# A change to a kernel

A Trainium2 kernel in raw Bass. Each change is traced through the code before it is run; then its result is given, and at the end why.

## The inputs

From the reference program:

~~~python
kernel_name = 'mk_gps_d1_gnn_r32_6f88d7'
~~~

The reference program's inputs, by name, type and shape:

~~~text
x: float32 [625, 256]
src: int32 [20625]
dst: int32 [20625]
edge_attr_64: float32 [20625, 64]
L0_gnn_Wn: float32 [3, 256, 256]
L0_gnn_bn: float32 [3, 256]
L0_gnn_We: float32 [3, 64, 256]
L0_gnn_be: float32 [3, 256]
L0_gnn_Wc: float32 [3, 512, 256]
L0_gnn_bc: float32 [3, 256]
L0_gnn_gamma: float32 [3, 256]
L0_gnn_beta: float32 [3, 256]
L0_mix_t: float32 [4]
L0_mix_w_qkv: float32 [256, 384]
L0_mix_mem_kv: float32 [2, 4, 32, 4]
L0_mix_w_out: float32 [128, 256]
L0_mix_b_out: float32 [256]
L0_mix_g_out: float32 [256]
L0_mix_g_pre: float32 [256]
L0_ffn_w1s: float32 [255, 256]
L0_ffn_b1s: float32 [255]
L0_ffn_w2s: float32 [255, 256, 256]
L0_ffn_b2s: float32 [255, 256]
~~~

## The kernel

This version passes the check below. Parts that the changes do not touch are left out, as marked.

~~~python
import numpy as np
import concourse.bass as bass
from concourse import mybir
from contextlib import ExitStack
F32 = mybir.dt.float32
BF16 = mybir.dt.bfloat16
F16 = mybir.dt.float16
I32 = mybir.dt.int32
ALU = mybir.AluOpType
ACT = mybir.ActivationFunctionType
AX = mybir.AxisListType
N = 625
D = 256
TP = 128
NT = 5
R = NT * TP
LAST = N - 4 * TP
DE = 64
EC = DE + 3
EP = 125
EB = 2 * EP
NB = 83
EG = 6
NG = -(-NB // EG)
HR = 6
ED = 3
WX = 22
JX = WX * NT
BD = 512 // NT
E_TAIL = 6 * 512 + (N - 6 * BD) * NT
NL = 3
H, DH, MEM = 4, 32, 4
HID = H * DH
LEVELS = 8
NODES = 2 ** LEVELS - 1
LEAVES = 2 ** (LEVELS - 1)
WIN = 64
NW = 10
RING = 68
PAIRS = RING // 2
EARLY = 25
NS = 16
HEAD = 8
NLHS = 5
SUM_BANKS = (0, 1, 2, 3, 5, 6)
NSEC = 4
RU = 12
EPS_LN = 1e-5
EPS_NORM = 1e-12
SORTED = range(1, LEVELS)
ORDER = (6, 3, 1, 4, 7, 2, 5)
PLACE = {l: t for t, l in enumerate(ORDER)}
FIXED = {l: [n for n in range(2 ** l) if n < HEAD or n % 2] for l in SORTED}
MOVED = {l: 2 ** l - len(FIXED[l]) for l in SORTED}
UNITS = {l: MOVED[l] + NW - 1 for l in SORTED}
BASE = {l: sum(UNITS[m] for m in ORDER[:PLACE[l]]) for l in SORTED}
BASE2 = {l: sum(len(FIXED[m]) for m in ORDER[:PLACE[l]]) for l in SORTED}
PAIR0 = {l: sum(2 ** (m - 1) for m in ORDER[:PLACE[l]]) for l in SORTED}
U = sum(UNITS.values())
U2 = sum(len(f) for f in FIXED.values())
COLS = {l: slice(BASE[l], BASE[l] + UNITS[l]) for l in SORTED}
HALF = ((0, 512), (512, R))
LG_AT = ((5, 0), (5, NODES), (6, 0), (6, NODES), (7, 0))
B2_AT = tuple([(1, k) for k in range(2, 9)] + [(2, k) for k in range(4, 7)])
UPPER = [(l, k) for l in ORDER for k in range(UNITS[l]) if k < len(FIXED[l]) or (l, k) in B2_AT]
UP = {lk: n for n, lk in enumerate(UPPER)}
UP_FIXED = [UP[l, k] for l in ORDER for k in range(len(FIXED[l]))]
Z2_AT = ((4, 0), (7, 0), (5, 0), (4, D), (7, D))
TOP_V = (NW - 1) * WIN * 1025
TOP_PE = (RING - 1) * 4096 + (NW - 1) * D
class Chain:
    def __init__(self, eng, sem):
        self.eng, self.sem, self.n = eng, sem, 0
    def __call__(self, ins):
        ins.then_inc(self.sem, 1)
        self.n += 1
    def wait(self):
        self.eng.wait_ge(self.sem, self.n)
STEP_E = round(EB * N / ((NB - 0.5) * EB) * 2 ** 13)
SHIFT_E = 16
BASE_E = STEP_E // 2 - (WX - 1) * 2 ** 12 + SHIFT_E * 2 ** 13
def first_column(b):
    return max(0, min(N - WX, (b * STEP_E + BASE_E >> 13) - SHIFT_E))
def pieces(c0, c1, step):
    cuts = [c0] + [c for c in range(step, N, step) if c0 < c < c1] + [c1]
    return list(zip(cuts[:-1], cuts[1:]))
def rows(i):
    return TP if i < NT - 1 else LAST
def graph_layer(nc, x, src, dst, edge, Wn, bn, We, be, Wc, bc, gamma, beta, w_qkv, mem_kv, w_out, b_out, g_out,
                g_pre, w1s, b1s, w2s, b2s, out):
    ctx = ExitStack()
    with ctx:
        def sem(name):
            return ctx.enter_context(nc.semaphore(name))
        def sb(name, shape, dt=F32):
            return ctx.enter_context(nc.sbuf_tensor(name, shape, dt))
        def part(region, at, p, *dims):
            n = int(np.prod(dims))
            names = "abcd"[:len(dims)]
            flat = region[0:p, at:at + n]
            if len(dims) == 1:
                return flat
            return flat.rearrange(f"p ({' '.join(names)}) -> p {' '.join(names)}", **dict(zip(names, dims)))
        def part16(region, at, p, dt, *dims):
            n = int(np.prod(dims))
            names = "abcd"[:len(dims)]
            flat = region[0:p, at:at + n // 2].bitcast(dt)
            if len(dims) == 1:
                return flat
            return flat.rearrange(f"p ({' '.join(names)}) -> p {' '.join(names)}", **dict(zip(names, dims)))
# ... lines 111 to 119 left out
        w_root = sb("w_root", [128, 2, D])
# ... lines 121 to 123 left out
        zeros_b = sb("zeros_b", [128, 512], BF16)
# ... lines 125 to 168 left out
        hT = part(reg_w, 3072, 128, 2, R)
# ... lines 170 to 205 left out
        AT = part(reg_q, 0, 128, NT, R)
# ... lines 207 to 211 left out
        ET = part(reg_q, 7680, EC, R)
# ... lines 213 to 216 left out
        path = part16(reg_q, 3840, 128, BF16, NT, 256)
        leafb = path[:, :, LEAVES:2 * LEAVES]
        gw = part(reg_q, 2560, 128, NT, 256)
        side = part16(reg_q, 5120, 128, BF16, NT, 256, 2)
        onpath = part(reg_q, 5720, 128, NT, 256)
# ... lines 222 to 246 left out
        ps = ctx.enter_context(nc.psum_tensor("ps", [128, 8, 512], F32))
        ps_flat = ps[:, :, :].rearrange("p b c -> p (b c)")
        lg_pairs = ps[:, 5:7, 0:2 * NODES].rearrange("p b (t n) -> p b t n", t=2)
# ... lines 250 to 258 left out
        v_chain, s_chain, g_chain = sem("v_chain"), sem("s_chain"), sem("g_chain")
        x_pad, made = sem("x_pad"), sem("made")
        MADE = {n: i + 1 for i, n in enumerate((
# ... lines 262 to 271 left out
        P_ATT = {n: i + 1 for i, n in enumerate(("mkv", "kT", "kmax", "context", "sums", "qT", "values"))}
# ... lines 273 to 279 left out
        AT_V = {b: n + 1 for n, b in enumerate((0, 2, 4, 6))}
        AT_S = {b: n + 1 for n, b in enumerate((1, 3, 5))}
# ... lines 282 to 285 left out
        p_lg, v_side, s_abs, s_gw, path_ready, g_gw, p_root, s_root, g_acc = (sem(n) for n in (
            "p_lg", "v_side", "s_abs", "s_gw", "path_ready", "g_gw", "p_root", "s_root", "g_acc"))
        p_cnt, v_cnt, p_pre, v_pre, p_rk, v_rank, v_Pm, p_gwT, s_gwT = (sem(n) for n in (
            "p_cnt", "v_cnt", "p_pre", "v_pre", "p_rk", "v_rank", "v_Pm", "p_gwT", "s_gwT"))
        colp_ready, tabs_u, pool_tabs, below_ready = (sem(n) for n in ("colp_ready", "tabs_u", "pool_tabs", "below_ready"))
        TABS = {n: i + 1 for i, n in enumerate(("steps", "nodes", "addresses"))}
# ... lines 292 to 296 left out
        def loads_of(p):
            return (in_ring[p % NS], 16 * (p // NS + 1))
        def level_of(p):
            return [l for l in ORDER if PAIR0[l] <= p][-1]
        def last_step(p):
            l = level_of(p)
            if MOVED[l] == 0:
                return BASE[l] + UNITS[l]
            return BASE[l] + max(p - PAIR0[l] + 6, HEAD + 1)
        def blocks(g):
            return range(g * EG, min((g + 1) * EG, NB))
        def registers(ap, engine, top):
            _, values = nc.values_load_multi_w_load_instructions(
                ap, engines=[engine], min_val=0, max_val=top,
                skip_runtime_bounds_check_because="tables of columns that are clamped where they are made")
            return values
        def within(value, top):
            return nc.s_assert_within(value, 0, top,
                                      skip_runtime_bounds_check_because="fields of packed tables, clamped where they are made")
        block = ctx.enter_context(nc.Block())
        def edge_group(e, g):
            to, sem_ = raw[:, g % ED, :].rearrange("p (b c) -> p b c", b=EG), in_ed[g % ED]
            n = len(blocks(g)) - (g == NG - 1)
            frm = edge[g * EG * EB:(g * EG + n) * EB, :].rearrange("(b p c) f -> p b (c f)", p=EP, c=2)
            e.dma_start(to[0:112, 0:n, :], frm[0:112]).then_inc(sem_, 16)
            e.dma_start(to[112:EP, 0:n, :], frm[112:EP]).then_inc(sem_, 16)
            if g == NG - 1:
                last = edge[(NB - 1) * EB:(NB - 1) * EB + EP, :]
                e.dma_start(to[0:63, n, 0:DE], last[0:EP:2]).then_inc(sem_, 16)
                e.dma_start(to[63:EP, n, 0:DE], last[1:EP:2]).then_inc(sem_, 16)
        def raw_loaded(g):
            return (in_ed[g % ED], 32 * (g // ED + 1) + (32 if g == NG - 1 else 0))
        def at_bank(b):
            d0, d1 = b * BD, min((b + 1) * BD, N)
            return (AT[:, :, d0:d1].rearrange("p t d -> p d t"),
                    ps[:, b, 0:(d1 - d0) * NT].rearrange("p (d t) -> p d t", t=NT))
        @block.sync
        def _(e):
# ... lines 335 to 343 left out
            for j, v in ends:
                e.dma_start(idxi[80:NB - 1, j, :], v[80 * EB:(NB - 1) * EB].rearrange("(g e) -> g e", e=EB)
                            ).then_inc(in_idx, 16)
                for h in range(2):
                    cut = (NB - 1) * EB
                    e.dma_start(idxi[NB - 1:NB, j, h * EP:(h + 1) * EP], v[cut:cut + EP].unsqueeze(0)).then_inc(in_idx, 16)
            for l in range(NL):
                e.dma_start(wn[:, :, l, :], Wn[l].rearrange("(k p) d -> p k d", p=128)).then_inc(in_wn[l], 16)
# ... lines 352 to 361 left out
            e.dma_start(w1[0:112, 1, :], w1s[128:240, :]).then_inc(in_w1s, 16)
            e.dma_start(w1[112:127, 1, :], w1s[240:NODES, :]).then_inc(in_w1s, 16)
            for g in range(NL, NG):
                if g >= ED:
# ... lines 366 to 371 left out
            e.dma_start(b2t[0:112, 1, :], b2s[128:240, :]).then_inc(in_late, 16)
            e.dma_start(b2t[112:127, 1, :], b2s[240:NODES, :]).then_inc(in_late, 16)
            e.dma_start(w_root[:, :, :], w2s[0].rearrange("(k p) d -> p k d", p=128)).then_inc(in_late, 16)
            def pair(p):
                l = level_of(p)
                n0 = 2 ** l - 1 + 2 * (p - PAIR0[l])
                e.dma_start(ring[:, p % PAIRS, :].rearrange("p (n c) -> p n c", n=2),
                            w2s[n0:n0 + 2].rearrange("n (p k) d -> p n (k d)", p=128)
                            ).then_inc(in_ring[p % NS], 16)
            e.wait_ge(edges_end, 1)
            e.wait_ge(s_w1T, 1)
            for p in range((NODES - 1) // 2):
                if p == 23:
                    e.wait_ge(l_y, NT)
                if p == EARLY:
                    e.wait_ge(v_rank, 1)
                    e.wait_ge(x_rest, 4)
                    e.wait_ge(g_gw, 1)
                    e.wait_ge(s_root, NT)
                if p == EARLY + 5:
                    e.wait_ge(colp_ready, 1)
                    e.wait_ge(s_gwT, NT)
                if p == EARLY + 7:
# ... lines 395 to 408 left out
        def _(e):
# ... lines 410 to 425 left out
            c.wait()
            e.affine_select(out=below[:, :], in_=below[:, :], compare_op=ALU.is_gt, fill=0.0, base=0,
                            pattern=[[1, 128]], channel_multiplier=-1).then_inc(made, 1)
            e.iota(row0[:, :], [[0, 1]], base=0, channel_multiplier=1,
# ... lines 430 to 440 left out
            e.memset(ones_b[:, :], 1.0).then_inc(made, 1)
            e.memset(zeros_b[:, :], 0.0).then_inc(made, 1)
            c(e.memset(bd, 0.0))
            c.wait()
# ... lines 445 to 456 left out
            e.iota(ids[:, :, 1], [[TP, NT]], base=0, channel_multiplier=0,
                   allow_small_or_imprecise_dtypes=True).then_inc(made, 1)
            e.tensor_scalar(row65[:, :], row0[:, :], DE + 0.5, None, ALU.is_gt).then_inc(made, 1)
            e.wait_ge(acc_ready, 1)
            c(e.memset(ET[0:DE, N:R], 0.0))
# ... lines 462 to 472 left out
                            pattern=[[3, LEVELS], [0, 128]], channel_multiplier=-1).then_inc(pool_tabs, 1)
            c(e.memset(tab_v[:, :], 0))
            c(e.memset(below_f, 1.0))
            c.wait()
            e.affine_select(out=below_f, in_=below_f, compare_op=ALU.is_gt, fill=0.0, base=0,
                            pattern=[[1, 128]], channel_multiplier=-1).then_inc(below_ready, 1)
            for l in SORTED:
                ins = e.memset(first[:, COLS[l]], float(2 * PAIR0[l] % RING))
                if l < LEVELS - 1:
                    c(ins)
                else:
                    ins.then_inc(pool_tabs, 1)
            e.wait_ge(in_late, 112)
            for i in range(NT):
                e.wait_ge(l_xh, (NL - 1) * NT + i + 1)
                c(e.tensor_tensor(y[:, i, :], xhat[:, i, :], gamma_b[:, :], ALU.mult))
                c.wait()
                e.tensor_tensor(y[:, i, :], y[:, i, :], beta_b[:, :], ALU.add).then_inc(g_y, 1)
            e.wait_ge(x1_ready, NT)
            e.wait_ge(xn_ready, 2 * NT)
            for q, parts in enumerate((slice(0, NT - 1), slice(NT - 1, NT))):
                e.wait_ge(x_cut, q + 1)
                e.tensor_tensor(rest[:, parts, :], xf[:, parts, :], xp[:, 0, parts, :], ALU.subtract).then_inc(x_rest, 1)
            e.wait_ge(path_ready, 1)
            for q, parts in enumerate((slice(0, NT - 1), slice(NT - 1, NT))):
                e.wait_ge(x_cut, q + 3)
                e.wait_ge(x_rest, q + 1)
                e.tensor_tensor(xp[:, 2, parts, :], rest[:, parts, :], xp[:, 1, parts, :], ALU.subtract).then_inc(x_rest, 1)
            e.wait_ge(s_gw, 1)
            e.tensor_tensor(onpath[:, :, 0:NODES], gw[:, :, 0:NODES], path[:, :, 1:NODES + 1], ALU.mult).then_inc(g_gw, 1)
            e.wait_ge(v_Pm, NT)
            for i in range(NT):
                e.wait_ge(s_root, i + 1)
                e.tensor_tensor(acc[:, i, :], acc[:, i, :], root[:, i, :], ALU.add).then_inc(g_acc, 1)
            c(e.memset(acc2, 0.0))
            e.wait_ge(tabs_u, TABS["addresses"])
            c.wait()
            for n, (l, k) in enumerate(UPPER):
                u = BASE[l] + k
                if k < len(FIXED[l]) and k % RU == 0:
                    offs = registers(tab_v[0:1, u:u + min(RU, len(FIXED[l]) - k)], mybir.EngineType.Pool, TOP_V)
                e.wait_ge(cleared, n + 1)
                if n >= 1:
                    e.wait_ge(added, n)
                if k < len(FIXED[l]):
                    to = acc2[:, bass.ds(within(offs[k % RU] >> 10, (NW - 1) * WIN) * (D // 2 // WIN), D // 2)]
                    e.tensor_tensor(to, to, second[:, (BASE2[l] + k) % NSEC, :], ALU.add).then_inc(added, 1)
                else:
                    i, half = divmod(B2_AT.index((l, k)), 2)
                    to = acc[half * WIN:(half + 1) * WIN, i, :]
                    e.tensor_tensor(to, to, consts[half * WIN:(half + 1) * WIN, :], ALU.add).then_inc(added, 1)
            e.wait_ge(tokens, 1)
            e.wait_ge(s_acc, 48)
            for j in range(NT):
                e.wait_ge(os_ready, 4 * (j // 2 + 1))
                e.indirect_dma_start(out[:, :], bass.IndirectOffsetOnAxis(token[:, j:j + 1], 0), os_[:, j, :], None,
                                     bounds_check=N - 1, oob_is_err=False, compute_op=ALU.add).then_inc(s_out, 16)
        @block.scalar
        def _(e):
# ... lines 532 to 538 left out
            def features(g):
                if g == 0:
                    e.wait_ge(made, MADE["er_ones"])
                e.wait_ge(*raw_loaded(g))
                n = 2 * len(blocks(g)) - (g == NG - 1)
                e.copy(er[:, 2 * g * EG:2 * g * EG + n, 0:DE],
                       raw[:, g % ED, 0:n * DE].rearrange("p (n f) -> p n f", f=DE)).then_inc(er_ready, 1)
            def wn_T(l):
                e.wait_ge(p_wnT, l + 1)
                e.copy(WnT[:, l % 2, :, :], ps[:, 5, :].rearrange("p (f k) -> p f k", f=2)).then_inc(s_wnT, 1)
            def raug(l):
                e.wait_ge(p_raug, l + 1)
                e.copy(rhs_aug[0:66, l, :], ps[0:66, 6, 0:D]).then_inc(s_raug, 1)
            def w12(l):
                for k in range(2):
                    e.wait_ge(p_w12, 2 * l + k + 1)
                    e.copy(W12[:, k, l, :], ps[:, 4 + 3 * k, :]).then_inc(s_w12, 1)
            def z2_first(i):
                e.wait_ge(l_z2, i + 1)
                e.copy(z2_0[:, i, :], ps[:, Z2_AT[i][0], Z2_AT[i][1]:Z2_AT[i][1] + D]).then_inc(l_z2e, 1)
# ... lines 559 to 564 left out
            for i in range(NT):
                e.wait_ge(p_xnT, i + 1)
                e.copy(hT[:, :, i * TP:(i + 1) * TP],
                       ps[:, 2 + i % 2, 0:2 * TP].rearrange("p (k t) -> p k t", k=2)).then_inc(s_hT, 1)
            e.wait_ge(p_we, 1)
            e.copy(lhs_e[:, :, :, 0:DE].rearrange("p f l c -> p l f c"),
                   ps[:, 7, 0:NL * 2 * DE].rearrange("p (l f c) -> p l f c", l=NL, f=2)).then_inc(s_we, 1)
            e.wait_ge(s16_ready, 1)
            for i in range(NT):
                e.wait_ge(p_qkv, i + 1)
                e.activation(qkv[:, i, :], ps[:, i % 2, 0:3 * HID], ACT.Copy,
                             scale=small[:, 24 + i:25 + i]).then_inc(s_qkv, 1)
            wn_T(0)
            e.wait_ge(p_idx, 1)
            e.wait_ge(idx_T, 1)
            c(e.copy(idxT[:, :, :, :].rearrange("p j b q -> p j q b"),
                     ps[0:EP, 2, 0:6 * NB].rearrange("p (j q b) -> p j q b", j=3, q=2)))
            e.wait_ge(tabs_e, 1)
            e.copy(baseT[:, :], ps[0:EP, 3, 2 * NB:3 * NB]).then_inc(idx_S, 1)
            raug(0)
            features(0)
            w12(0)
            wn_T(1)
            raug(1)
            e.wait_ge(v_sub, 1)
            e.activation(qkv[:, :, 0:HID], qkv[:, :, 0:HID], ACT.Exp).then_inc(s_exp, 1)
            e.wait_ge(v_sub, 2)
            e.activation(small[0:MEM, 200:200 + HID], small[0:MEM, 200:200 + HID], ACT.Exp).then_inc(s_exp, 1)
            e.wait_ge(v_sub, 3)
            e.activation(qkv[:, :, HID:2 * HID], qkv[:, :, HID:2 * HID], ACT.Exp).then_inc(s_exp, 1)
            features(1)
            w12(1)
            wn_T(2)
            raug(2)
            features(2)
            w12(2)
            features(3)
            e.wait_ge(p_w1T, 1)
            e.copy(w1T[:, :, 0:NODES], ps[:, 5, :].rearrange("p (k n) -> p k n", k=2)[:, :, 0:NODES]).then_inc(s_w1T, 1)
            e.wait_ge(p_att, P_ATT["qT"])
            c(e.copy(qT[:, 0:4 * TP], ps[:, 3, :]))
            e.copy(qT[:, 4 * TP:], ps[:, 6, 0:TP]).then_inc(s_qT, 1)
            for i in range(3):
                z2_first(i)
            features(4)
            for i in range(3, NT):
                z2_first(i)
            for i in range(NT):
                e.wait_ge(v_mo, i + 1)
                e.activation(sq[:, i, :], acc[:, i, :], ACT.Square,
                             accum_out=small[:, 740 + i:741 + i]).then_inc(s_sq, 1)
            e.wait_ge(s_sq, NT)
            e.activation(small[:, 740:740 + NT], small[:, 740:740 + NT], ACT.Sqrt).then_inc(s_sq, 1)
            for g in range(5, NG):
                features(g)
            e.wait_ge(edges_end, 1)
            e.wait_ge(ET_ones, 1)
            e.copy(ET[0:EC, 0:512], ps[0:EC, 7, :]).then_inc(E_main, 1)
            def at_part(b):
                at_to, at_frm = at_bank(b)
                e.copy(at_to, at_frm).then_inc(at_ready_s, 1)
            def c_part(n):
                c0, c1 = HALF[n]
                e.wait_ge(p_c, n + 1)
                e.copy(c_row[:, c0:c1], ps[:, 7, 0:c1 - c0]).then_inc(c_ready, 1)
# ... lines 630 to 634 left out
            for l in range(NL):
# ... lines 636 to 639 left out
                def relu(i):
                    e.wait_ge(l_t, l * NT + i + 1)
                    for k in range(2):
                        ins = e.activation(hT[:, k, i * TP:(i + 1) * TP], ps[:, 5 + i % 3, k * TP:(k + 1) * TP], ACT.Relu,
                                           bias=vecT[:, k, 9 + l:10 + l], scale=vecT[:, k, 6 + l:7 + l])
                        if k == 0:
                            c(ins)
                        else:
                            ins.then_inc(l_hT, 1)
                for i in range(NT):
                    e.wait_ge(l_r, l * NT + i + 1)
                    e.activation(rstd[:, i:i + 1], mv[:, i, 1:2], ACT.Sqrt, bias=epsc[:, i:i + 1]).then_inc(l_sq, 1)
                    if i >= 2 and l < NL - 1:
                        relu(i - 2)
                if l < NL - 1:
                    relu(NT - 2)
                    relu(NT - 1)
            def cut(q, n, frm):
                i0, i1 = (0, NT - 1, NT)[n:n + 2]
                e.copy(xp[:, q, i0:i1, :], frm[:, i0:i1, :]).then_inc(x_cut, 1)
            e.wait_ge(l_r, NL * NT + 1)
            e.activation(rstd[:, 0:NT - 1], rv[:, 1, 0:NT - 1], ACT.Sqrt).then_inc(l_sq, 1)
            def x_T(i):
                e.wait_ge(p_xnT, NT + i + 1)
                e.copy(hT[:, :, i * TP:(i + 1) * TP],
                       ps[:, i, 0:2 * TP].rearrange("p (k t) -> p k t", k=2)).then_inc(s_hT, 1)
            x_T(0)
            x_T(1)
            e.wait_ge(l_r, NL * NT + 2)
            e.activation(rstd[:, NT - 1:NT], rv[:, 1, NT - 1:NT], ACT.Sqrt).then_inc(l_sq, 1)
            x_T(2)
            x_T(3)
            e.wait_ge(xn_ready, 2 * NT - 1)
            cut(0, 0, xf)
            x_T(4)
            c(e.activation(shares[:, 0:1], ones[:, 0:1], ACT.Gelu))
            e.wait_ge(xn_ready, 2 * NT)
            cut(0, 1, xf)
            e.wait_ge(x_rest, 1)
            cut(1, 0, rest)
            e.wait_ge(x_rest, 2)
            cut(1, 1, rest)
            e.wait_ge(v_side, 2)
            c(e.activation(gw[:, 0:4, 0:NODES].rearrange("p (b t) n -> p b t n", b=2), lg_pairs, ACT.Abs))
            e.activation(gw[:, 4, 0:NODES], ps[:, 7, 0:NODES], ACT.Abs).then_inc(s_abs, 1)
            c.wait()
            e.wait_ge(s_abs, 1)
            e.activation(gw[:, :, 0:NODES], gw[:, :, 0:NODES], ACT.Gelu).then_inc(s_gw, 1)
            e.wait_ge(s_gw, 1)
            e.wait_ge(p_root, 1)
            for i in range(NT):
                e.activation(root[:, i, :], ps[:, i, D:2 * D], ACT.Copy, scale=gw[:, i, 0:1]).then_inc(s_root, 1)
            def sorted_tokens(m):
                k, (c0, c1) = m // 2, HALF[m % 2]
                e.wait_ge(p_sort, m + 1)
                e.copy(xsT[:, k, c0:c1], ps[:, m, 0:c1 - c0]).then_inc(s_sort, 1)
            sorted_tokens(0)
            sorted_tokens(1)
            e.wait_ge(p_rows, 1)
            c(e.copy(leaf_rows[:, 0:512], ps[0:3 * LEVELS, 5, :]))
            e.copy(leaf_rows[:, 512:R], ps[0:3 * LEVELS, 6, 0:R - 512]).then_inc(s_rows, 1)
            for n, (c0, c1) in enumerate(HALF):
                e.wait_ge(p_spread, n + 1)
                e.copy(nleaf[:, c0:c1], ps[:, (4, 7)[n], 0:c1 - c0]).then_inc(spread_read, 1)
            sorted_tokens(2)
            sorted_tokens(3)
            e.wait_ge(p_tok, 1)
            e.copy(tokp[:, :, :].rearrange("p t q -> p (t q)"), ps[:, 4, 0:2 * NT]).then_inc(s_tok, 1)
            e.wait_ge(g_acc, NT)
            for i in range(NT):
                e.wait_ge(p_gwT, i + 1)
                c(e.copy(gwT[:, 0, i * TP:(i + 1) * TP], ps[:, (7, 2)[i % 2], 0:TP]))
                e.copy(gwT[0:127, 1, i * TP:(i + 1) * TP], ps[0:127, (7, 2)[i % 2], TP:2 * TP]).then_inc(s_gwT, 1)
# ... lines 713 to 727 left out
        def _(e):
# ... lines 729 to 779 left out
            c(e.tensor_scalar(tw[:, 0:1], lim[:, 0:1], w0[:, 1:2], -0.5, ALU.subtract, ALU.is_lt))
            c(e.tensor_scalar(tw[:, 1:2], lim[:, 1:2], w0[:, 1:2], WX - 0.5, ALU.subtract, ALU.is_gt))
            c.wait()
            c(e.tensor_tensor(tw[:, 2:3], tw[:, 0:1], tw[:, 1:2], ALU.add))
# ... lines 784 to 795 left out
            def edge_hots(g):
# ... lines 797 to 802 left out
                s0 = g % HR * EG
                def pairs(to, w, j):
                    e_keys = idxH[:, j, b:b + n, :].unsqueeze(2).broadcast_to([EP, n, w, 2])
                    return e.tensor_tensor(to, iota2[0:EP, 0:w, :].unsqueeze(1).broadcast_to([EP, n, w, 2]), e_keys,
                                           ALU.is_equal)
                pairs(jhot[:, s0:s0 + n, :, :], JX, 1)
# ... lines 809 to 881 left out
            with e.If(again > 0):
                w = Chain(e, w_keys)
                e.wait_ge(idx_S, 1)
                old = idxT[:, 2, :, :]
                w(e.tensor_scalar(key_o, old, WX - 0.5, None, ALU.is_gt))
                w(e.tensor_scalar(key_u, old, -0.5, None, ALU.is_lt))
                w(e.scalar_tensor_tensor(out=key_5, in0=old, scalar=-float(NT), in1=idxT[:, 1, :, :], op0=ALU.mult, op1=ALU.add))
# ... lines 889 to 915 left out
            def at_part(b):
                at_to, at_frm = at_bank(b)
                e.tensor_copy(at_to, at_frm).then_inc(at_ready, 1)
# ... lines 919 to 925 left out
            def times_share(l, i):
                if l > 0:
                    e.wait_ge(l_hT, (l - 1) * NT + i + 1)
                tile = slice(i * TP, (i + 1) * TP)
                e.tensor_tensor(hTc[:, :, tile], hT[:, :, tile], c_row[:, tile].unsqueeze(1).broadcast_to([128, 2, TP]),
                                ALU.mult).then_inc(hc_ready, 1)
            e.wait_ge(c_ready, 1)
# ... lines 933 to 940 left out
            def layer_tile(l, i):
# ... lines 942 to 945 left out
                e.bn_aggr(mv[:, i, :], stats[:, i, :]).then_inc(l_r, 1)
                if l == NL - 1 and i >= 2:
                    tile_end(i - 2)
                e.wait_ge(l_r, n)
# ... lines 950 to 956 left out
            def tile_end(i):
                e.wait_ge(g_y, i + 1)
                e.scalar_tensor_tensor(out=acc[:, i, :], in0=y[:, i, :], scalar=0.0, in1=acc[:, i, :], op0=ALU.max,
                                       op1=ALU.add).then_inc(x1_ready, 1)
                e.wait_ge(x1_ready, i + 1)
                c(e.bn_stats(stats[:, i, :], acc[:, i, :]))
            for l in range(NL - 1):
                for i in range(NT):
                    layer_tile(l, i)
                    if i >= 3:
                        times_share(l + 1, i - 3)
                for i in range(2, NT):
                    times_share(l + 1, i)
            def norm_end(i0, i1):
                c.wait()
                for i in range(i0, i1):
                    c(e.bn_aggr(mv[:, i, :], stats[:, i, :]))
                c.wait()
                c(e.tensor_scalar(rv[:, 0, i0:i1], mv[:, i0:i1, 1], EPS_LN, None, ALU.add))
                c.wait()
                e.reciprocal(rv[:, 1, i0:i1], rv[:, 0, i0:i1]).then_inc(l_r, 1)
                e.wait_ge(l_sq, NL * NT + (1 if i0 == 0 else 2))
                for i in range(i0, i1):
                    e.tensor_scalar(xf[:, i, :], acc[:, i, :], mv[:, i, 0:1], rstd[:, i:i + 1], ALU.subtract,
                                    ALU.mult).then_inc(xn_ready, 1)
            for i in range(NT):
                layer_tile(NL - 1, i)
            tile_end(NT - 2)
            norm_end(0, NT - 1)
            tile_end(NT - 1)
            norm_end(NT - 1, NT)
            for to, frm, n in ((side[:, 0:4, 0:NODES, :].rearrange("p (b t) n s -> p b t n s", b=2), lg_pairs, NT - 1),
                               (side[:, 4, 0:NODES, :], ps[:, 7, 0:NODES], NT)):
                e.wait_ge(p_lg, n)
                c(e.tensor_scalar(to[..., 0], frm, 0.0, None, ALU.is_le))
                e.tensor_scalar(to[..., 1], frm, 0.0, None, ALU.is_gt).then_inc(v_side, 1)
            c(e.memset(path[:, :, 1:2], 1.0))
            e.wait_ge(v_side, 2)
            c.wait()
            for l in range(LEVELS - 1):
                n = 2 ** l
                ins = e.tensor_tensor(path[:, :, 2 * n:4 * n].rearrange("p t (k two) -> p t k two", two=2),
                                      path[:, :, n:2 * n].unsqueeze(3).broadcast_to([128, NT, n, 2]),
                                      side[:, :, n - 1:2 * n - 1, :], ALU.mult)
                if l < LEVELS - 2:
                    c(ins)
                    c.wait()
                else:
                    ins.then_inc(path_ready, 1)
            e.wait_ge(path_ready, 1)
            e.wait_ge(p_cnt, 1)
            e.tensor_copy(count[:, :], ps[:, 7, 0:1]).then_inc(v_cnt, 1)
            c(e.tensor_tensor(rb, leafb, iota[:, 0:LEAVES].unsqueeze(1).broadcast_to([128, NT, LEAVES]), ALU.mult))
            c.wait()
            c(e.tensor_reduce(out=cols[:, :, 0], in_=rb, axis=AX.X, op=ALU.add))
            e.wait_ge(p_rk, 1)
            c.wait()
            c(e.tensor_tensor(rb[:, 0:4, :], leafb[:, 0:4, :], ps[:, 5, :].rearrange("p (t n) -> p t n", t=4), ALU.mult))
            c(e.tensor_tensor(rb[:, 4, :], leafb[:, 4, :], ps[:, 6, 0:LEAVES], ALU.mult))
            c.wait()
            e.tensor_reduce(out=rank[:, :], in_=rb, axis=AX.X, op=ALU.add).then_inc(v_rank, 1)
            e.wait_ge(v_rank, 1)
            for i in range(NT):
                e.tensor_scalar(Pm[:, i, :], iota[:, :], rank[:, i:i + 1], None, ALU.is_equal).then_inc(v_Pm, 1)
            e.wait_ge(p_pre, 1)
            c(e.tensor_scalar(Gw, ps[0:NW - 1, 7, 128:128 + LEAVES], bound[0:NW - 1, :], None, ALU.is_lt))
            e.tensor_scalar(pre_i, ps[0:1, 7, 128:128 + LEAVES], float(R - 1), None, ALU.min).then_inc(v_pre, 1)
            e.wait_ge(g_gw, 1)
            for l in range(1, LEVELS):
                c(e.tensor_reduce(out=cols[:, :, l], in_=onpath[:, :, 2 ** l - 1:2 ** (l + 1) - 1], axis=AX.X, op=ALU.add))
            c.wait()
            c(e.tensor_copy(colp[:, :, :, 0], cols[:, :, :]))
# ... lines 1029 to 1032 left out
            c.wait()
            e.tensor_tensor(colp[:, :, :, 2], colr[:, :, :], colp[:, :, :, 1], ALU.subtract).then_inc(colp_ready, 1)
            e.wait_ge(made, MADE["kk"])
            e.wait_ge(pool_tabs, 2)
# ... lines 1037 to 1085 left out
            def level_rows(t, n):
                c0, c1 = HALF[n]
                if n == 0:
                    if t > 1:
                        e.wait_ge(lhs_full, BASE[ORDER[t - 1]])
                        e.wait_ge(lhs2_full, BASE2[ORDER[t - 1]])
                    c(e.tensor_scalar(nrow[:, t % 2 * R:(t % 2 + 1) * R], nleaf, LEVELS - 1 - ORDER[t], None,
                                      ALU.logical_shift_right))
                e.wait_ge(p_spread, 2 * t + n + 3)
                e.tensor_tensor(xs[t % 2][:, :, c0:c1], xsT[:, :, c0:c1],
                                ps[:, 5 + n if t == 0 else 7, 0:c1 - c0].unsqueeze(1).broadcast_to([128, 2, c1 - c0]),
                                ALU.mult).then_inc(spread_read, 1)
            def masked(to, t, off, node):
                nodes = nrow[:, t % 2 * R:(t % 2 + 1) * R]
                return e.scalar_tensor_tensor(out=to, in0=nodes[:, bass.ds(off, WIN)].unsqueeze(1).broadcast_to([128, 2, WIN]),
                                              scalar=node, in1=xs[t % 2][:, :, bass.ds(off, WIN)], op0=ALU.is_equal,
                                              op1=ALU.mult)
# ... lines 1103 to 1107 left out
            for t, l in enumerate(ORDER):
                e.wait_ge(spread_read, 2 * t + 4)
                c.wait()
                for k in range(UNITS[l]):
                    u = BASE[l] + k
                    if u % RU == 0 and u > 0:
                        offs = registers(tab_v[0:1, u:min(u + RU, U)], mybir.EngineType.DVE, TOP_V)
                    if u >= NLHS:
# ... lines 1116 to 1142 left out
        def _(e):
            def mm(to, lhsT, rhs, start, stop):
                return e.matmul(to, lhsT, rhs, start=start, stop=stop, skip_group_check=True)
            def tr(to, frm, k):
                return e.transpose(to, frm, ident[0:k, 0:k])
            def keep_busy(bank, n):
                for _ in range(n):
                    mm(ps[:, bank, :], zeros_b[:, 0:128], zeros_b[:, :], False, False)
# ... lines 1151 to 1154 left out
            ins.then_inc(p_vec, 1)
            def wn_T(l):
                e.wait_ge(in_wn[l], 16)
                if l > 0:
                    e.wait_ge(s_wnT, l)
                for f in range(2):
                    for k in range(2):
                        ins = tr(ps[:, 5, f * 256 + k * 128:f * 256 + (k + 1) * 128], wn[:, k, l, f * 128:(f + 1) * 128], 128)
                ins.then_inc(p_wnT, 1)
            def raug(l):
                if l == 0:
                    e.wait_ge(lhs_cols, 1)
                    e.wait_ge(s_we, 1)
                    e.wait_ge(in_bc, 16)
                else:
                    e.wait_ge(s_raug, l)
                e.wait_ge(in_wc[l], 16)
                for f in range(2):
                    mm(ps[0:66, 6, 0:D], lhs_e[:, f, l, :], wc[:, 2 + f, l, :], f == 0, False)
                for f in range(2):
                    ins = mm(ps[0:66, 6, 0:D], lhs_n[:, f, l, :], wc[:, f, l, :], False, f == 1)
                ins.then_inc(p_raug, 1)
            def w12(l):
                e.wait_ge(s_wnT, l + 1)
                for k in range(2):
                    if l == 0:
                        e.wait_ge(s_we, 1)
                    else:
                        e.wait_ge(s_w12, 2 * l + k - 1)
                    for half in range(2):
                        for f in range(2):
                            ins = mm(ps[:, 4 + 3 * k, half * D:(half + 1) * D], WnT[:, l % 2, f, k * 128:(k + 1) * 128],
                                     wc[:, 2 * half + f, l, :], f == 0, f == 1)
                    ins.then_inc(p_w12, 1)
# ... lines 1189 to 1244 left out
            for i in range(NT):
                n = rows(i)
                mm(ps[:, 0, 0:HID], qkv[0:n, i, 2 * HID:], qkv[0:n, i, HID:2 * HID], i == 0, False)
            mm(ps[:, 0, 0:HID], mkvT[:, 1, :], small[0:MEM, 200:200 + HID], False, True).then_inc(p_att, 1)
            for i in range(NT):
                n = rows(i)
                mm(ps[:, 1, 0:1], qkv[0:n, i, HID:2 * HID], ones[0:n, 0:1], i == 0, False)
            mm(ps[:, 1, 0:1], small[0:MEM, 200:200 + HID], ones[0:MEM, 0:1], False, True).then_inc(p_att, 1)
            e.wait_ge(v_q, 1)
            e.wait_ge(s_raug, NL)
# ... lines 1255 to 1261 left out
            def z2_first(i):
                b, o = Z2_AT[i]
                if i >= 3:
                    e.wait_ge(l_z2e, i - 2)
                for k in range(2):
                    ins = mm(ps[:, b, o:o + D], hT[:, k, i * TP:(i + 1) * TP], W12[:, k, 0, D:2 * D], k == 0, k == 1)
                ins.then_inc(l_z2, 1)
# ... lines 1269 to 1278 left out
            for i in range(3, NT):
                z2_first(i)
            e.wait_ge(made, MADE["zeros_b"])
            for b in (2, 3, 6, 5, 4, 7, 1, 0):
                if b in (5, 4, 7):
# ... lines 1284 to 1287 left out
            for g in range(NG):
                e.wait_ge(hots, g + 1)
                e.wait_ge(er_ready, g + 1)
                for b in blocks(g):
                    c0, s = first_column(b), b % (HR * EG)
                    for q in range(2 if b < NB - 1 else 1):
                        for d0, d1 in pieces(c0, c0 + WX, BD):
                            o = d0 % BD * NT
                            mm(ps[:, d0 // BD, o:o + (d1 - d0) * NT], bhot[:, s, :, q],
                               jhot[:, s, (d0 - c0) * NT:(d1 - c0) * NT, q], False, False)
                        for d0, d1 in pieces(c0, c0 + WX, 512):
                            o = 7 * 512 + d0 if d0 < 512 else E_TAIL + d0 - 512
                            ins = mm(ps_flat[0:EC, o:o + d1 - d0], er[:, 2 * b + q, :],
                                     dhot[:, 2 * s + q, d0 - c0:d1 - c0], False, False)
                ins.then_inc(edge_done, 1)
            (again,) = registers(tab_any[0:1, 0:1], mybir.EngineType.PE, 1)
            with e.If(again > 0):
                e.sem_inc(w_done, 1)
                with e.Fori(0, NB) as g:
                    for q in range(2):
                        e.wait_ge(w_hot, g * 12 + q * 6 + 6)
                        for b in range(7):
                            n = min(BD, N - b * BD) * NT
                            mm(ps[:, b, 0:n], wide_b, wide_j[:, b * BD:b * BD + n // NT, :].rearrange("p d t -> p (d t)"),
                               False, False)
                        mm(ps[0:EC, 7, :], wide_e, wide_d[:, 0:512], False, False)
                        mm(ps_flat[0:EC, E_TAIL:E_TAIL + N - 512], wide_e, wide_d[:, 512:N], False,
                           False).then_inc(w_done, 1)
            mm(ps_flat[:, 511:512], zeros_b[:, 0:128], zeros_b[:, 0:1], False, False).then_inc(edges_end, 1)
            def h_w2(l, tiles):
                for i in tiles:
                    e.wait_ge(l_hT, (l - 1) * NT + i + 1)
                    for k in range(2):
                        ins = mm(ps[:, i, 0:D], hT[:, k, i * TP:(i + 1) * TP], W12[:, k, l, D:2 * D], k == 0, k == 1)
                    ins.then_inc(l_z2, 1)
            def own(l, i):
                e.wait_ge(hc_ready, l * NT + i + 1)
                for k in range(2):
                    mm(ps[:, i, 0:D], hTc[:, k, i * TP:(i + 1) * TP], W12[:, k, l, 0:D], l > 0 and k == 0, False)
                return mm(ps[:, i, 0:D], ET[:, i * TP:(i + 1) * TP], rhs_aug[:, l, :], False, l == 0)
            def around(l, i):
                for j in range(NT):
                    ins = mm(ps[:, i, 0:D], AT[:, j, i * TP:(i + 1) * TP], (z2 if l else z2_0)[:, j, :], l == 0 and j == 0,
                             l > 0 and j == NT - 1)
                return ins
            def back(l, i):
                e.wait_ge(l_xh, l * NT + i + 1)
                if i >= 3:
                    e.wait_ge(l_hT, l * NT + i - 2)
                for k in range(2):
                    ins = tr(ps[:, 5 + i % 3, k * TP:(k + 1) * TP], xhat[:, i, k * 128:(k + 1) * 128], 128)
                ins.then_inc(l_t, 1)
            def share_row(n):
                c0, c1 = HALF[n]
                return mm(ps[:, 7, 0:c1 - c0], row65[DE:DE + 2, 0:1].broadcast_to([2, 128]), ET[DE:DE + 2, c0:c1], True, True)
            e.wait_ge(E_main, 1)
            keep_busy(7, 9)
            e.wait_ge(E_ready, 1)
            share_row(0).then_inc(p_c, 1)
# ... lines 1347 to 1365 left out
            for l in range(1, NL):
# ... lines 1367 to 1370 left out
                for i in range(NT):
                    around(l, i).then_inc(l_y, 1)
                    if i >= 2 and l < NL - 1:
                        back(l, i - 2)
                if l < NL - 1:
# ... lines 1376 to 1379 left out
            for b, n in ((5, 2), (6, 2), (7, 1)):
                mm(ps[:, b, 0:n * NODES].rearrange("p (t n) -> p t n", t=n), ones[0:1, :],
                   b1_b[0:1, :].unsqueeze(1).broadcast_to([1, n, NODES]), True, False)
            keep_busy(7, 12)
            def x_T(i):
                e.wait_ge(xn_ready, NT + i + 1)
                for k in range(2):
                    ins = tr(ps[:, i, k * TP:(k + 1) * TP], xf[:, i, k * 128:(k + 1) * 128], 128)
                ins.then_inc(p_xnT, 1)
            def logits(i):
                b, o = LG_AT[i]
                e.wait_ge(s_hT, NT + i + 1)
                for k in range(2):
                    ins = mm(ps[:, b, o:o + NODES], hT[:, k, i * TP:(i + 1) * TP], w1T[:, k, 0:NODES], False, k == 1)
                ins.then_inc(p_lg, 1)
            x_T(0)
            x_T(1)
            logits(0)
            x_T(2)
            logits(1)
            x_T(3)
            logits(2)
            x_T(4)
            logits(3)
            logits(4)
            for i in range(NT):
                for k in range(2):
                    mm(ps[:, i, D:2 * D], hT[:, k, i * TP:(i + 1) * TP], w_root[:, k, :], k == 0, k == 1)
            keep_busy(4, 8)
            mm(ps[:, 4, 0:D], zeros_b[:, 0:128], zeros_b[:, 0:D], False, False).then_inc(p_root, 1)
            e.wait_ge(made, MADE["zeros_b"])
            e.wait_ge(s_abs, 1)
            keep_busy(7, 2)
            e.wait_ge(path_ready, 1)
            for i in range(NT):
                ins = mm(ps[:, 7, 0:1], leafb[:, i, :], ones_b[:, 0:1], i == 0, i == NT - 1)
            ins.then_inc(p_cnt, 1)
            mm(ps[:, 5, :], zeros_b[:, 0:128], zeros_b[:, :], True, True)
            mm(ps[:, 6, 0:LEAVES], zeros_b[:, 0:128], zeros_b[:, 0:LEAVES], True, True)
            for i in range(NT):
                to = ps[:, 5, i * LEAVES:(i + 1) * LEAVES] if i < 4 else ps[:, 6, 0:LEAVES]
                for j in range(i):
                    mm(to, ones_b[:, :], leafb[:, j, :], False, False)
                mm(to, below[:, :], leafb[:, i, :], False, False)
            e.wait_ge(v_cnt, 1)
            e.wait_ge(below_ready, 1)
            counts = count[:, 0:1].broadcast_to([128, 128])
            mm(ps[:, 5, :].rearrange("p (t n) -> p t n", t=4), counts, below_f.unsqueeze(1).broadcast_to([128, 4, LEAVES]),
               False, True)
            mm(ps[:, 6, 0:LEAVES], counts, below_f, False, True).then_inc(p_rk, 1)
            mm(ps[0:NW - 1, 7, 128:128 + LEAVES], count[:, 0:1].broadcast_to([128, NW - 1]), below_f, True, True
               ).then_inc(p_pre, 1)
            def sort_tokens(k, i):
                e.wait_ge(v_Pm, i + 1)
                for q in range(3):
                    for n, (c0, c1) in enumerate(HALF):
                        ins = mm(ps[:, 2 * k + n, 0:c1 - c0], xp[:, q, i, k::2], Pm[:, i, c0:c1],
                                 q == 0 and i == 0, q == 2 and i == NT - 1)
                if i == NT - 1:
                    ins.then_inc(p_sort, 2)
            e.wait_ge(s_root, NT)
            keep_busy(3, 8)
            e.wait_ge(x_rest, 4)
            for i in range(NT):
                sort_tokens(0, i)
            sort_tokens(1, 0)
            e.wait_ge(colp_ready, 1)
            for i in range(NT):
                for n, (c0, c1) in enumerate(HALF):
                    ins = mm(ps[0:3 * LEVELS, 5 + n, 0:c1 - c0], colp[:, i, :, :].rearrange("p q r -> p (q r)"),
                             Pm[:, i, c0:c1], i == 0, i == NT - 1)
            ins.then_inc(p_rows, 1)
            def spread(t, n):
                c0, c1 = HALF[n]
                if t > 0:
                    e.wait_ge(spread_read, 2 * t + n + 2)
                if t == 1:
                    e.wait_ge(s_gwT, NT)
                mm(ps[:, (4, 7)[n] if t < 0 else 5 + n if t == 0 else 7, 0:c1 - c0], sel[:, ORDER[t] if t >= 0 else 0, :],
                   leaf_rows[:, c0:c1], True, True).then_inc(p_spread, 1)
            for i in range(1, NT):
                sort_tokens(1, i)
                if i == 2:
                    e.wait_ge(s_rows, 1)
                    e.wait_ge(pool_tabs, 1)
                    e.wait_ge(v_pre, 1)
                    for t in (-1, 0):
                        for n in range(2):
                            spread(t, n)
                if i == 3:
                    e.wait_ge(tabs_u, TABS["steps"])
                    mm(ps[:, 6, 128:128 + 2 * U], ones_b[0:NW - 1, :], cmp.rearrange("p f u -> p (f u)"), True, True
                       ).then_inc(p_pre, 1)
            e.wait_ge(spread_read, 2)
            e.wait_ge(made, MADE["ids"])
            for j in range(NT):
                for i in range(NT):
                    ins = mm(ps[:, 4, 2 * j:2 * j + 2], Pm[:, i, j * TP:(j + 1) * TP], ids[:, i, :], i == 0, i == NT - 1)
            ins.then_inc(p_tok, 1)
            e.wait_ge(g_gw, 1)
            e.wait_ge(s_sort, 3)
            for i in range(NT):
                if i >= 2:
                    e.wait_ge(s_gwT, i - 1)
                tr(ps[:, (7, 2)[i % 2], 0:TP], onpath[:, i, 0:128], 128)
                tr(ps[0:127, (7, 2)[i % 2], TP:2 * TP], onpath[:, i, 128:NODES], 128).then_inc(p_gwT, 1)
                keep_busy(0, 1)
            keep_busy(0, 2)
            e.wait_ge(s_sort, 4)
            e.wait_ge(s_gwT, 4)
            e.wait_ge(s_tok, 1)
            for b in range(5):
                mm(ps[:, b, :], zeros_b[:, 0:128], zeros_b[:, :], True, True)
            keep_busy(4, 3)
            e.wait_ge(tabs_u, TABS["addresses"])
            for t, l in enumerate(ORDER):
                for k in range(UNITS[l]):
                    u = BASE[l] + k
                    if u % RU == 0:
                        at = registers(tab_pe[0:1, u:min(u + RU, U)], mybir.EngineType.PE, TOP_PE)
                    if k == 1 and t < len(ORDER) - 1:
                        spread(t + 1, 0)
                    if k == 4 and t < len(ORDER) - 1:
                        spread(t + 1, 1)
                    second = k < len(FIXED[l])
# ... lines 1505 to 1521 left out
                    for h in range(2):
                        ins = mm(ps_flat[0:WIN, bass.ds(at_w, D)], lhs[:, u % NLHS, h, :],
                                 ring_flat[:, bass.ds(at_n + h * D, D)], False, False)
                        if second:
                            at_b = (2 * PAIR0[l] + FIXED[l][k]) % RING * 2 * D + h * D
# ... lines 1527 to 1536 left out
_INS = ["x", "src", "dst", "edge_attr_64", "L0_gnn_Wn", "L0_gnn_bn", "L0_gnn_We", "L0_gnn_be", "L0_gnn_Wc", "L0_gnn_bc",
        "L0_gnn_gamma", "L0_gnn_beta", "L0_mix_w_qkv", "L0_mix_mem_kv", "L0_mix_w_out", "L0_mix_b_out",
        "L0_mix_g_out", "L0_mix_g_pre", "L0_ffn_w1s", "L0_ffn_b1s", "L0_ffn_w2s", "L0_ffn_b2s"]
def kernel(**inputs):
# ... lines 1541 to 1543 left out
    from concourse.bass_utils import run_bass_kernel_spmd as _run
    nc = _bacc.Bacc("TRN2", target_bir_lowering=False, num_devices=1)
    arrays, args = {}, []
    for name in _INS:
        a = _np.ascontiguousarray(inputs[name])
        arrays[f"in_{name}_dram"] = a
        args.append(nc.dram_tensor(f"in_{name}_dram", a.shape, _mybir.dt.from_np(a.dtype), kind="ExternalInput").ap())
    out = nc.dram_tensor("out_0_dram", (N, D), F32, kind="ExternalOutput").ap()
# ... lines 1552 to 1555 left out
~~~

## The check

Each version is built for the chip and then run in the instruction-level simulator with its race detector on. The run must end, and the outputs must be finite and agree with the reference within bounds. A version can fail by a data race, a semaphore race, a deadlock, NaN or inf, wrong values, a read of memory that it has not written, or a refusal by the build. The simulator fills memory that was never written with NaN and refuses most reads of bytes that still belong to an earlier tile.

## Change 1, to the kernel above

~~~diff
--- before.py
+++ after.py
@@ -494,13 +494,13 @@
                 e.wait_ge(x_cut, q + 1)
                 e.tensor_tensor(rest[:, parts, :], xf[:, parts, :], xp[:, 0, parts, :], ALU.subtract).then_inc(x_rest, 1)
             e.wait_ge(path_ready, 1)
+            e.wait_ge(s_gw, 1)
+            e.tensor_tensor(onpath[:, :, 0:NODES], gw[:, :, 0:NODES], path[:, :, 1:NODES + 1], ALU.mult).then_inc(g_gw, 1)
             for q, parts in enumerate((slice(0, NT - 1), slice(NT - 1, NT))):
                 e.wait_ge(x_cut, q + 3)
                 e.wait_ge(x_rest, q + 1)
                 e.tensor_tensor(xp[:, 2, parts, :], rest[:, parts, :], xp[:, 1, parts, :], ALU.subtract).then_inc(x_rest, 1)
-            e.wait_ge(s_gw, 1)
-            e.tensor_tensor(onpath[:, :, 0:NODES], gw[:, :, 0:NODES], path[:, :, 1:NODES + 1], ALU.mult).then_inc(g_gw, 1)
-            e.wait_ge(v_Pm, NT)
+            e.wait_ge(colp_ready, 1)
             for i in range(NT):
                 e.wait_ge(s_root, i + 1)
                 e.tensor_tensor(acc[:, i, :], acc[:, i, :], root[:, i, :], ALU.add).then_inc(g_acc, 1)
@@ -588,13 +588,13 @@
             raug(1)
             e.wait_ge(v_sub, 1)
             e.activation(qkv[:, :, 0:HID], qkv[:, :, 0:HID], ACT.Exp).then_inc(s_exp, 1)
+            w12(1)
             e.wait_ge(v_sub, 2)
             e.activation(small[0:MEM, 200:200 + HID], small[0:MEM, 200:200 + HID], ACT.Exp).then_inc(s_exp, 1)
+            wn_T(2)
             e.wait_ge(v_sub, 3)
             e.activation(qkv[:, :, HID:2 * HID], qkv[:, :, HID:2 * HID], ACT.Exp).then_inc(s_exp, 1)
             features(1)
-            w12(1)
-            wn_T(2)
             raug(2)
             features(2)
             w12(2)
@@ -675,16 +675,16 @@
             c(e.activation(shares[:, 0:1], ones[:, 0:1], ACT.Gelu))
             e.wait_ge(xn_ready, 2 * NT)
             cut(0, 1, xf)
+            e.wait_ge(p_lg, NT)
+            c(e.activation(gw[:, 0:4, 0:NODES].rearrange("p (b t) n -> p b t n", b=2), lg_pairs, ACT.Abs))
+            e.activation(gw[:, 4, 0:NODES], ps[:, 7, 0:NODES], ACT.Abs).then_inc(s_abs, 1)
+            c.wait()
+            e.wait_ge(s_abs, 1)
+            e.activation(gw[:, :, 0:NODES], gw[:, :, 0:NODES], ACT.Gelu).then_inc(s_gw, 1)
             e.wait_ge(x_rest, 1)
             cut(1, 0, rest)
             e.wait_ge(x_rest, 2)
             cut(1, 1, rest)
-            e.wait_ge(v_side, 2)
-            c(e.activation(gw[:, 0:4, 0:NODES].rearrange("p (b t) n -> p b t n", b=2), lg_pairs, ACT.Abs))
-            e.activation(gw[:, 4, 0:NODES], ps[:, 7, 0:NODES], ACT.Abs).then_inc(s_abs, 1)
-            c.wait()
-            e.wait_ge(s_abs, 1)
-            e.activation(gw[:, :, 0:NODES], gw[:, :, 0:NODES], ACT.Gelu).then_inc(s_gw, 1)
             e.wait_ge(s_gw, 1)
             e.wait_ge(p_root, 1)
             for i in range(NT):
@@ -985,13 +985,13 @@
             norm_end(0, NT - 1)
             tile_end(NT - 1)
             norm_end(NT - 1, NT)
-            for to, frm, n in ((side[:, 0:4, 0:NODES, :].rearrange("p (b t) n s -> p b t n s", b=2), lg_pairs, NT - 1),
-                               (side[:, 4, 0:NODES, :], ps[:, 7, 0:NODES], NT)):
-                e.wait_ge(p_lg, n)
-                c(e.tensor_scalar(to[..., 0], frm, 0.0, None, ALU.is_le))
-                e.tensor_scalar(to[..., 1], frm, 0.0, None, ALU.is_gt).then_inc(v_side, 1)
+            for i in range(NT):
+                e.wait_ge(p_lg, i + 1)
+                frm = ps[:, LG_AT[i][0], LG_AT[i][1]:LG_AT[i][1] + NODES]
+                c(e.tensor_scalar(side[:, i, 0:NODES, 0], frm, 0.0, None, ALU.is_le))
+                e.tensor_scalar(side[:, i, 0:NODES, 1], frm, 0.0, None, ALU.is_gt).then_inc(v_side, 1)
             c(e.memset(path[:, :, 1:2], 1.0))
-            e.wait_ge(v_side, 2)
+            e.wait_ge(v_side, NT)
             c.wait()
             for l in range(LEVELS - 1):
                 n = 2 ** l
@@ -1404,9 +1404,8 @@
             logits(4)
             for i in range(NT):
                 for k in range(2):
-                    mm(ps[:, i, D:2 * D], hT[:, k, i * TP:(i + 1) * TP], w_root[:, k, :], k == 0, k == 1)
-            keep_busy(4, 8)
-            mm(ps[:, 4, 0:D], zeros_b[:, 0:128], zeros_b[:, 0:D], False, False).then_inc(p_root, 1)
+                    ins = mm(ps[:, i, D:2 * D], hT[:, k, i * TP:(i + 1) * TP], w_root[:, k, :], k == 0, k == 1)
+            ins.then_inc(p_root, 1)
             e.wait_ge(made, MADE["zeros_b"])
             e.wait_ge(s_abs, 1)
             keep_busy(7, 2)
@@ -1429,20 +1428,22 @@
             mm(ps[:, 6, 0:LEAVES], counts, below_f, False, True).then_inc(p_rk, 1)
             mm(ps[0:NW - 1, 7, 128:128 + LEAVES], count[:, 0:1].broadcast_to([128, NW - 1]), below_f, True, True
                ).then_inc(p_pre, 1)
-            def sort_tokens(k, i):
+            def sort_tokens(k, i, parts):
                 e.wait_ge(v_Pm, i + 1)
-                for q in range(3):
+                for q in parts:
                     for n, (c0, c1) in enumerate(HALF):
                         ins = mm(ps[:, 2 * k + n, 0:c1 - c0], xp[:, q, i, k::2], Pm[:, i, c0:c1],
                                  q == 0 and i == 0, q == 2 and i == NT - 1)
-                if i == NT - 1:
+                if q == 2 and i == NT - 1:
                     ins.then_inc(p_sort, 2)
             e.wait_ge(s_root, NT)
             keep_busy(3, 8)
+            for i in range(NT):
+                sort_tokens(0, i, range(2))
             e.wait_ge(x_rest, 4)
             for i in range(NT):
-                sort_tokens(0, i)
-            sort_tokens(1, 0)
+                sort_tokens(0, i, range(2, 3))
+            sort_tokens(1, 0, range(3))
             e.wait_ge(colp_ready, 1)
             for i in range(NT):
                 for n, (c0, c1) in enumerate(HALF):
@@ -1458,7 +1459,7 @@
                 mm(ps[:, (4, 7)[n] if t < 0 else 5 + n if t == 0 else 7, 0:c1 - c0], sel[:, ORDER[t] if t >= 0 else 0, :],
                    leaf_rows[:, c0:c1], True, True).then_inc(p_spread, 1)
             for i in range(1, NT):
-                sort_tokens(1, i)
+                sort_tokens(1, i, range(3))
                 if i == 2:
                     e.wait_ge(s_rows, 1)
                     e.wait_ge(pool_tabs, 1)
~~~

### Trace

**1. Hunks, in the diff's order.**
- Pool: the `onpath` product (inc `g_gw`) moves ahead of the two `xp[:, 2]` subtractions. The wait before the `acc` additions changes from `v_Pm >= NT` to `colp_ready >= 1`.
- Scalar, early: `w12(1)` and `wn_T(2)` move up between the three `Exp` activations.
- Scalar, late: the `Abs`/`Gelu` block moves ahead of `cut(1, 0)` and `cut(1, 1)`. Its wait `v_side >= 2` becomes `p_lg >= NT`. It reads banks 5, 6, 7 and writes `gw`.
- Vector: `side` is made tile by tile, on `p_lg >= i + 1`, and `v_side` now reaches NT = 5.
- PE: `keep_busy(4, 8)` and the zero matmul on bank 4 go, and `p_root` is raised by the last root matmul.
- PE: `sort_tokens` takes `parts`. For k = 0, parts 0 and 1 run before `x_rest >= 4`, and part 2 runs after it.

**2. Pool: does the new order form a cycle?** `onpath` needs `path_ready` and `s_gw`. `s_gw` comes from scalar, which needs `p_lg >= 5`, `xn_ready` and its own `s_abs`, nothing later from Pool. The `xp[:, 2]` operations then need `x_cut` 3 and 4. Scalar raises these after `x_rest` 1 and 2, which Pool raised before `path_ready`. `colp_ready` needs `g_gw`, already raised by Pool, plus `p_pre`, which PE raises before its `s_root` wait. Lines 1029 to 1032 of the vector code are left out. The printed waits form no cycle.

**3. Pool: bytes of `onpath`.** `onpath` is `reg_q` words 5720 to 7000 and `side` is 5120 to 6400, so they overlap. Vector's last read of `side` is the product that raises `path_ready`, and Pool still waits `e.wait_ge(path_ready, 1)` first. Where `xp`, `rest` and `root` lie is left out.

**4. Scalar, early.** `w12(1)` needs `p_w12` 3 and 4. PE's `w12(1)` needs `s_wnT >= 2`, given by `wn_T(1)` earlier on scalar, and `s_w12 >= 1` and 2, given by `w12(0)`. `wn_T(2)` needs PE's `wn_T(2)`, which waits `s_wnT >= 2`. PE's calling order is in left-out lines 1189 to 1244. Whether a wait on `s_exp` precedes PE's `w12(1)` there cannot be settled, and nothing printed shows one.

**5. Vector: tile-wise reads against PE's logits.** `LG_AT` puts tiles 0 and 1 in bank 5, tiles 2 and 3 in bank 6, and tile 4 in bank 7. The old loop waited `p_lg >= 4` before touching banks 5 and 6. For i = 0 the wait is now `p_lg >= 1`, and the read is bank 5, columns 0 to 255. `logits(1)` writes bank 5, columns 255 to 510, and raises `p_lg` to 2 only afterwards.

Is there another order? Vector reaches this loop after its last `xn_ready` increment, which makes the count 10. PE's `logits(1)` needs only `s_hT >= 7`, with no wait by Vector on it. Likewise i = 2 reads bank 6 on `p_lg >= 3`, while `logits(3)`, which follows `x_T(4)`, writes bank 6. The columns are disjoint, but the bank and all quadrants are shared. The Trainium skill's PSUM page says a collision goes by bank and quadrant, not by address. So this overlap is not excluded by any semaphore, although PE may often be ahead.

**6. Scalar `Abs` against Vector.** Old code: `e.wait_ge(v_side, 2)` before `Abs` placed all Vector reads of banks 5 to 7 first. New code: `e.wait_ge(p_lg, NT)`. Both engines may read banks 5, 6 and 7 in the same interval. The same page counts ScalarE read against VectorE read as a collision. On bytes alone these are two reads, so whether a byte-only detector reports them is a separate matter. `gw`, words 2560 to 3840, overlaps neither `path` (3840 to 4480) nor `side`. Its overlap with `AT` (0 to 3200) is safe, since PE has passed its `AT` matmuls once `p_lg` is 5.

**7. PE: what now protects bank 7?** After the root matmuls PE runs:
`e.wait_ge(s_abs, 1)`
`keep_busy(7, 2)`
`e.wait_ge(path_ready, 1)`

`keep_busy(7, 2)` is two matmuls writing `ps[:, 7, :]`, all 512 columns. Formerly `s_abs` implied `v_side >= 2`, because scalar waited on it, so Vector had finished with bank 7. Now scalar's path to `s_abs` waits on `xn_ready >= 10`, `p_lg >= 5` and its own work, never on `v_side`.

Vector's i = 4 trip reads `ps[:, 7, 0:255]` twice, for `is_le` and `is_gt`, after `p_lg >= 5` and after eight earlier operations. Does anything make PE wait for them? The `path_ready` wait would, but it stands after `keep_busy`. `made` is unrelated, and `p_root` no longer has filler in front. Nothing makes Vector wait for PE either. Thus a PE write and a Vector read of the same bytes of bank 7 are unordered.

**8. Would they overlap in time as well?** Vector's PSUM operations cost about (120 + 255)/0.96, near 390 ns, so bank 7 is read roughly 3.1 to 3.9 µs after the loop starts. Scalar's two `Abs` operations take (172 + 1020)/1.2 and (172 + 255)/1.2, about 1.35 µs together, after `p_lg` 5 and the cut of the last tile. `s_abs` can well fire before Vector reaches bank 7. Adding zeros leaves the values intact in an orderly simulation, so the fault would show as a race rather than as wrong numbers.

**9. `p_root`.** Matmuls complete in program order, so the increment on the last root matmul covers all ten. Scalar's root reads stay ordered.

**10. `sort_tokens`.** The first pass has q = 0 and 1, with start only at q = 0, i = 0. It raises nothing, as q ends at 1. The second pass has q = 2 and raises `p_sort` by 2 at i = 4. Banks 0 and 1 get no other start between the passes. `sort_tokens(1, 0, range(3))` raises nothing, and i = 4 raises 2, total 4. Early reads of `xp` parts 0 and 1 rest on `s_root >= 5`, which scalar raises after its four cuts in its strict FIFO. The split is sound.

**11. `v_side` count.** Five increments, one per tile, meet `e.wait_ge(v_side, NT)`. Vector's own path products are ordered by it and by `c.wait()`.

**12. Weighing.** No cycle and no wrong arithmetic appears. Three unordered PSUM pairs do: PE logits against Vector's tile reads in banks 5 and 6, scalar `Abs` against Vector reads, and `keep_busy(7, 2)` writing the very bytes Vector still reads in bank 7. The last needs no bank-level rule to count and is unordered on every schedule. The forecast is a data race in PSUM.

Verdict before the run: it fails with a data race (chance of passing: 6 in 100).

### Result

The version failed with a data race.

~~~text
PsumBankConflict: PSUM bank conflict (core 0): DVE READ(ps) and the earlier PE WRITE(ps) both use PSUM bank 5, partitions 0-31, and nothing orders them: the earlier instruction is PE instruction #710 and engine DVE is only synchronized with PE instructions through #706.
Prior Instruction I-10352 :  PE Matmult out=[dt.float32@ps_set+2815:[[4096, 128], [1, 255]]] in=[dt.float32@w1T_set+256:[[512, 128], [1, 255]], dt.float32@reg_w_set+3840:[[5440, 128], [1, 128]]] start_tensor_calc=False stop_tensor_calc=True tile_size=(128, 128) tile_position=(0, 0)  update:S[p_lg]++1
Current Instruction I-4336 : DVE TensorScalarPtr wait:S[p_lg]>=1 out=[dt.bfloat16@reg_set+61776:[[80000, 128], [2, 255]]] in=[dt.float32@ps_set+2560:[[4096, 128], [1, 255]], 0] op0=AluOpType.is_le reverse0=False op1=AluOpType.bypass reverse1=False apply_transpose=False is_tensor_scalar_addr=False is_scalar_tensor_tensor=False is_tensor_tensor_scan=False negate_second_output=False  update:S[v_chain]++1
~~~

## Trying a fix

Step 5: DVE's tile 0 read, at `p_lg` 1, meets PE #710, the `logits(1)` write at ps+2815, in bank 5. The repair must wait for each bank's last logits, and order `Abs` and `keep_busy(7, 2)` after all `v_side` reads (steps 6, 7).

~~~diff
--- before.py
+++ after.py
@@ -676,5 +676,5 @@
             e.wait_ge(xn_ready, 2 * NT)
             cut(0, 1, xf)
-            e.wait_ge(p_lg, NT)
+            e.wait_ge(v_side, NT)
             c(e.activation(gw[:, 0:4, 0:NODES].rearrange("p (b t) n -> p b t n", b=2), lg_pairs, ACT.Abs))
             e.activation(gw[:, 4, 0:NODES], ps[:, 7, 0:NODES], ACT.Abs).then_inc(s_abs, 1)
@@ -987,5 +987,5 @@
             norm_end(NT - 1, NT)
             for i in range(NT):
-                e.wait_ge(p_lg, i + 1)
+                e.wait_ge(p_lg, min(i // 2 * 2 + 2, NT))
                 frm = ps[:, LG_AT[i][0], LG_AT[i][1]:LG_AT[i][1] + NODES]
                 c(e.tensor_scalar(side[:, i, 0:NODES, 0], frm, 0.0, None, ALU.is_le))
~~~

The Vector thresholds become 2, 2, 4, 4, 5, so no logits write to a bank remains when its reads begin. `v_side >= 5` puts both `Abs` reads, and through `s_abs` PE's filler on bank 7, after Vector's reads. The path to `v_side` needs only earlier scalar work, so no new cycle appears. The main remaining risk is an overlap of `rest`, `xp` or `gw` in the left-out layout, exposed by the moved Pool and scalar operations. Chance of passing: 82 in 100.

The patched version passed the check.

The run confirms that the version with both edits passes. It tests neither edit alone, so it does not prove that the `v_side` wait was needed; the patched version was not run on a chip. The patch cures the fault. It gives up starting tiles 0 and 2 before their bank's second logits, and the overlap of `Abs` with Vector's reads. The move of `Abs` and `Gelu` ahead of the `rest` cuts stays.

## Why change 1 failed

The deciding rule comes from the Trainium skill's PSUM page and the message: order the accesses of two engines by bank and quadrant, not by address. The old kernel kept it by waiting for `NT - 1` logits before Vector touched banks 5 and 6. By that page, an overlap of a TensorE write and a VectorE read there raises `PSUM_COLLISION`, and the read mostly gets wrong data.

The trace in hindsight. Step 5 decided it. One statement there is false: `logits(1)` "needs only `s_hT >= 7`". `x_T(2)` stands before it on PE and waits `xn_ready >= 8`. The pair stays unordered.

Step 6 left open whether a byte-only detector would object. For a PE write against a Vector read, the message shows that disjoint columns of one bank suffice. How the check treats two reads remains untested.

The pairs of steps 6 and 7, scalar `Abs` and `keep_busy(7, 2)` against Vector's reads, were not reported. In the patched version `e.wait_ge(v_side, NT)` precedes `Abs`, so `s_abs` again implies that Vector has finished. The old kernel did this with `v_side >= 2`.

Steps 2, 3 and 4 partly rested on left-out lines.

To carry over. When a wait on a whole group of PSUM results is split into waits per tile, map each tile to its bank and check that every other engine's write to that bank, in the quadrants read, is ordered before the read by the count waited for, or is made to wait for the read. When a wait on a reader's semaphore is replaced by one on the writer's, look for later writers that relied on it indirectly.
